# Second layer norm, its transposes and the Wh matmuls: normalisation split between two engines, ReLU moved to the transpose evacuation, PE order interleaved

A Trainium2 kernel in raw Bass, reviewed for correctness before it was run.

## The reference

~~~python
import numpy as np
import jax
import jax.numpy as jnp
def _softmax(x, axis=-1):
    return jax.nn.softmax(x, axis=axis)
def _gelu(x):
    return jax.nn.gelu(x, approximate=True)
def _silu(x):
    return jax.nn.silu(x)
def _sigmoid(x):
    return jax.nn.sigmoid(x)
def _layernorm(x, axis=-1, eps=1e-05):
    m = jnp.mean(x, axis=axis, keepdims=True)
    v = jnp.var(x, axis=axis, keepdims=True)
    return (x - m) / jnp.sqrt(v + eps)
def _scatter_add(tgt, idx, src, axis=0):
    return tgt.at[idx].add(src)
def _segment_sum(src, seg, n):
    return jax.ops.segment_sum(src, seg, n)
kernel_name = 'mk_adj_preln_d2_adj_r2_2d683a'
def setup_inputs(seed: int=0):
    np.random.seed(seed)
    _w = jnp.asarray
    def _rec_inputs():
        import jax
        import jax.numpy as jnp
        _gk = jax.random.key(seed)
        x = -0.000929 + 1 * jax.random.normal(jax.random.fold_in(_gk, 1), (4096, 128), jnp.float32)
        _a = jax.random.bernoulli(jax.random.fold_in(_gk, 2), 0.00390625, (4096, 4096))
        adj = _a.astype(jnp.int32)
        return (x, adj)
    x, adj = _rec_inputs()
    def _L0_gnn_setup():
        import jax
        import jax.numpy as jnp
        import numpy as np
        from jax import lax
        N = 4096
        F = 128
        CHUNK = 64
        key = jax.random.key(seed)
        kx, ka = jax.random.split(key)
        X = jax.random.normal(kx, (N, F), dtype=jnp.float32)
        adj = jax.random.randint(ka, (N, N), 0, 2, dtype=jnp.int32)
        return {'X': X, 'adj': adj}
    _L0_gnn_all = _L0_gnn_setup()
    _L0_gnn_in = {k: v for k, v in _L0_gnn_all.items() if k in ()}
    del _L0_gnn_all
    def _L1_gnn_setup():
        import jax, jax.numpy as jnp
        import numpy as np
        NEG_INF = -9000000000000000.0
        ALPHA = 0.2
        key = jax.random.key(seed)
        k1, k2, k3, k4 = jax.random.split(key, 4)
        N, F_IN, H, D = (4096, 128, 4, 32)
        h = jax.random.normal(k1, (N, F_IN), dtype=jnp.float32)
        adj = jax.random.randint(k2, (N, N), 0, 2, dtype=jnp.int32)
        W = jax.random.normal(k3, (F_IN, H * D), dtype=jnp.float32) * (1.0 / np.sqrt(F_IN))
        a = jax.random.normal(k4, (1, H, 2 * D), dtype=jnp.float32)
        return {'h': h, 'adj': adj, 'W': W, 'a': a}
    _L1_gnn_all = _L1_gnn_setup()
    _L1_gnn_in = {k: v for k, v in _L1_gnn_all.items() if k in ('W', 'a')}
    del _L1_gnn_all
    return {'x': x, 'adj': adj, 'L1_gnn_W': _L1_gnn_in['W'], 'L1_gnn_a': _L1_gnn_in['a']}
def reference(x, adj, L1_gnn_W, L1_gnn_a):
    import jax
    import jax.numpy as jnp
    def _L0_gnn_ref(X, adj):
        import jax
        import jax.numpy as jnp
        import numpy as np
        from jax import lax
        N = 4096
        F = 128
        CHUNK = 64
        neg = jnp.finfo(X.dtype).min
        mask = adj != 0
        n, f = X.shape
        def body(_, mrows):
            vals = jnp.max(jnp.where(mrows[:, :, None], X[None, :, :], neg), axis=1)
            has_nbr = jnp.any(mrows, axis=1)
            return (None, jnp.where(has_nbr[:, None], vals, jnp.zeros((), X.dtype)))
        _, out = lax.scan(body, None, mask.reshape(n // CHUNK, CHUNK, n))
        return out.reshape(n, f)
    def _L1_gnn_ref(h, adj, W, a):
        import jax, jax.numpy as jnp
        import numpy as np
        NEG_INF = -9000000000000000.0
        ALPHA = 0.2
        N = h.shape[0]
        H = a.shape[1]
        D = a.shape[2] // 2
        Wh = (h @ W).reshape(N, H, D)
        a_src = a[0, :, :D]
        a_dst = a[0, :, D:]
        s_src = jnp.einsum('nhd,hd->nh', Wh, a_src)
        s_dst = jnp.einsum('nhd,hd->nh', Wh, a_dst)
        e = s_src[:, None, :] + s_dst[None, :, :]
        e = jnp.where(e >= 0, e, ALPHA * e)
        e = jnp.where(adj[:, :, None] > 0, e, NEG_INF)
        attention = jax.nn.softmax(e, axis=1)
        h_prime = jnp.einsum('ijh,jhd->ihd', attention, Wh)
        return jax.nn.elu(h_prime.reshape(N, H * D))
    h = jnp.maximum(_layernorm(x, axis=-1), 0.0)
    x = x + _L0_gnn_ref(h, adj)
    h = jnp.maximum(_layernorm(x, axis=-1), 0.0)
    x = x + _L1_gnn_ref(h, adj, L1_gnn_W, L1_gnn_a)
    return x
_drawn_inputs = setup_inputs
def setup_inputs(seed=0):
    import zlib
    import numpy as np
    out = dict(_drawn_inputs(seed))
    spreads = {}
    factors = {}
    for name, (base, spread) in spreads.items():
        noise = np.random.default_rng([zlib.crc32(name.encode()), seed]).standard_normal(out[name].shape)
        drawn = base * np.exp(spread * noise) if base else spread * noise
        out[name] = jnp.asarray(drawn.astype(out[name].dtype))
    for name, factor in factors.items():
        out[name] = (out[name] * factor).astype(out[name].dtype)
    return out
~~~

## The kernel before

This version passed the check below.

Parts that the change does not touch are left out, as marked.

~~~python
import numpy as np
import concourse.bass as bass
from concourse import mybir
from contextlib import ExitStack
F32 = mybir.dt.float32
BF16 = mybir.dt.bfloat16
F16 = mybir.dt.float16
I32 = mybir.dt.int32
ALU = mybir.AluOpType
ACT = mybir.ActivationFunctionType
AX = mybir.AxisListType
P = 128
WIN = 4
DIAG = 256.0
SCALE = 4096.0
EPS = 1e-5
ALPHA = 0.2
NEG_INF = 9000000000000000.0
SPREAD = 60.0
LARGEST = 1e6
def hold(engine, semaphore, value, passed):
    engine.wait_ge(semaphore, value)
    engine.sem_inc(passed, 1)
def emit(nc, x_dram, adj_dram, w_dram, a_dram, out_dram):
    N, F = x_dram.shape
    H, D2 = a_dram.shape[1], a_dram.shape[2]
    D = D2 // 2
    NC = N // P
    GW = 512
    NG = N // GW
    GB = GW // P
    E = F + 2 * H
# ... lines 33 to 36 left out
    mask_dram = nc.dram_tensor("mask_t_dram", (N, N), BF16, kind="Internal").ap()
# ... lines 38 to 40 left out
    s_dram = nc.dram_tensor("s_dram", (H, N), F32, kind="Internal").ap()
    ctx = ExitStack()
    def sem(name):
        return ctx.enter_context(nc.semaphore(name))
    with ctx:
        def sb(name, shape, dt, where=ctx):
            return where.enter_context(nc.sbuf_tensor(name, shape, dt))
        banks = [ctx.enter_context(nc.psum_tensor(f"bank{i}", [P, 512], F32)) for i in range(8)]
# ... lines 49 to 59 left out
        def statistics(vec, link, blocks, sqrt_in_ready, sqrt_done, count):
# ... lines 61 to 66 left out
            link(last)
            nc.vector.tensor_scalar(rstd[:, r], mv[:, r, 1], EPS, None, ALU.add).then_inc(sqrt_in_ready, 1)
            link(nc.vector.tensor_scalar(vareps[:, r], mv[:, r, 1], EPS, -0.5, ALU.add, ALU.mult))
            vec.wait_ge(sqrt_done, count)
# ... lines 71 to 82 left out
        with first:
# ... lines 84 to 91 left out
            with scope:
# ... lines 93 to 133 left out
                NU = NG * NC // WIN
                NV = NU // 2
                STEPS = WIN * NU
# ... lines 137 to 141 left out
                LATE = NG + 2
                FREE = NG
# ... lines 144 to 165 left out
                MORE = 2 ** NG
                with nc.Block() as block:
                    @block.sync
                    def _(sp):
# ... lines 170 to 180 left out
                        def count(w, s, q):
# ... lines 182 to 188 left out
                            else:
                                sp.wait_ge(stat, 9 * w + 3)
                                sp.dma_start(maxrow[:], rowmax[:]).then_inc(maxrow_in, 16)
                        sp.dma_start(xs[:, 0:WIN, :], x_view[:, 0:WIN, :]).then_inc(x_in, 16)
                        sp.dma_start(adjs[0][:], adj_tiles(0, 0)).then_inc(adj_in[0], 16)
                        sp.dma_start(xs[:, WIN:NC, :], x_view[:, WIN:NC, :]).then_inc(x_rest_in, 16)
                        sp.dma_start(adjs[1][:], adj_tiles(0, 1)).then_inc(adj_in[1], 16)
                        sp.dma_start(w_ext[:, 0:F], w_dram).then_inc(w_in, 16)
                        sp.wait_ge(a_zero, 1)
                        for k in range(2):
# ... lines 199 to 207 left out
                    def _(act):
                        def convert(v, s, q):
# ... lines 210 to 212 left out
                            wait(act, turned, n - WIN + 1)
                            nc.scalar.copy(adj16[q][:], adjs[s][:, :, q * P:(q + 1) * P]).then_inc(adj16_ready, 1)
                        def mask_out_of_psum(v, s, q):
                            n = WIN * (2 * v + s) + q
                            if q == 0:
                                wait(act, mask_out[s], 16 * v)
                            act.wait_ge(turned, n + 1)
                            nc.scalar.copy(mask_t[s][:, q, :], turn_ps[q % 2]).then_inc(mask_ready, 1)
                        def code_out_of_psum(v, s, q):
                            n = WIN * (2 * v + s) + q
                            wait(act, pick_ready, 2 * (n - 1))
                            wait(act, rest_ready, n - 1)
                            act.wait_ge(coded, n + 1)
                            nc.scalar.copy(code[q % 2][:], code_ps[:]).then_inc(code_ready, 1)
                        def rest_code_out_of_psum(v, s, q):
                            u = 2 * v + s
# ... lines 229 to 232 left out
                            dst = rest_code[:, slot, q, :] if isinstance(slot, int) else \
                                rest_code[:, bass.ds(slot, 1), q, :].rearrange("p o i -> p (o i)")
                            nc.scalar.copy(dst, rest_code_ps[:]).then_inc(rest_code_ready, 1)
                        def later(fn, v, s, q, by):
                            k = WIN * s + q + by
                            if not (isinstance(v, int) and v == NV - 1 and k >= 2 * WIN):
                                fn(v + k // (2 * WIN), k // WIN % 2, k % WIN)
                        def pair(v, between):
                            for s in range(2):
                                for q in range(WIN):
# ... lines 243 to 245 left out
                                    rest_code_out_of_psum(v, s, q)
                        def sqrt(k, blocks):
                            act.wait_ge(var_ready, k + 1)
                            nc.scalar.activation(rstd[:, blocks], rstd[:, blocks], ACT.Sqrt).then_inc(sqrt_done, 1)
                        sqrt(0, slice(0, WIN))
                        for q in range(3):
# ... lines 252 to 258 left out
                    def _(pe):
# ... lines 260 to 275 left out
                        def make_code(v, s, q):
                            n = WIN * (2 * v + s) + q
                            pe.wait_ge(mask_ready, n + 1)
                            wait(pe, code_ready, n)
                            nc.tensor.matmul(code_ps[:], rank_w[:], mask_t[s][:, q, :], start=True, stop=True).then_inc(coded, 1)
                        def make_rest_code(v, s, q):
                            n = WIN * (2 * v + s) + q
# ... lines 283 to 287 left out
                            nc.tensor.matmul(rest_code_ps[:], rank_w[:], rest[q][:], start=(q == 0), stop=True,
                                             skip_group_check=True).then_inc(rest_coded, 1)
                        def near(v, s, q, r):
                            u = 2 * v + s
# ... lines 292 to 376 left out
                    def _(pool):
# ... lines 378 to 387 left out
                        def chunk_steps(c, seen):
# ... lines 389 to 394 left out
                            yield lambda: link(nc.gpsimd.tensor_tensor(hc[:], x_c, flat(mv[:, c, 0:1]).to_broadcast([P, F]), ALU.subtract), 1)
                            yield lambda: link(nc.gpsimd.tensor_tensor(hc[:], hc[:], rstd[:, c].to_broadcast([P, F]), ALU.mult), 2)
                            yield lambda: link(nc.gpsimd.tensor_scalar(hc[:], hc[:], 0.0, SCALE, ALU.max, ALU.mult), 3)
                            yield lambda: link(nc.gpsimd.tensor_copy(flat(hparts[:, c, 0, :]), hc[:]), 4)
                            yield lambda: nc.gpsimd.tensor_tensor(flat(hparts[:, c, 1, :]), hc[:], flat(hparts[:, c, 0, :]),
                                                                  ALU.subtract).then_inc(h_ready, 1)
                        def pair(v, between):
                            end = isinstance(v, int) and v > 0
                            steps = [] if end else list(chunk_steps(WIN + v, 4 * v))
                            for s in range(2):
                                for q in range(WIN):
# ... lines 406 to 409 left out
                                    if k < len(steps):
                                        steps[k]()
                        nc.gpsimd.memset(ident[:], 0.0).then_inc(const_built, 1)
                        nc.gpsimd.memset(rank_w[:], 1.0).then_inc(const_built, 1)
                        pool.wait_ge(const_built, 2)
                        nc.gpsimd.affine_select(out=ident[:], in_=ident[:], compare_op=ALU.not_equal, fill=1.0,
                                                base=0, pattern=[[-1, P]], channel_multiplier=1).then_inc(const_built, 1)
                        nc.gpsimd.affine_select(out=rank_w[:], in_=rank_w[:], compare_op=ALU.is_gt, fill=0.0,
                                                base=0, pattern=[[1, P]], channel_multiplier=-1).then_inc(const_built, 1)
                        pool.wait_ge(const_built, 4)
                        nc.gpsimd.tensor_copy(ident16[:], ident[:]).then_inc(ident_built, 1)
                        nc.gpsimd.affine_select(out=rank_w[:], in_=rank_w[:], compare_op=ALU.not_equal, fill=DIAG,
                                                base=0, pattern=[[1, P]], channel_multiplier=-1).then_inc(rank_built, 1)
# ... lines 423 to 436 left out
                    def _(vec):
# ... lines 438 to 445 left out
                        def leftover_code(t):
                            slot = t % (2 * NG)
                            return rest_code[:, slot, :, :] if isinstance(slot, int) else \
                                rest_code[:, bass.ds(slot, 1), :, :].rearrange("p o q i -> p (o q) i")
                        def bits_value():
# ... lines 451 to 456 left out
                        def max_leftover(t):
                            before = vec.snap(n_over)
                            hold(vec, over_gathered, before + 1, vec_passed)
                            view = at(acc, t % NG, GW)
                            nc.vector.tensor_tensor(view, near_ps[0][:], view, ALU.max).then_inc(over_maxed, 1)
                            vec.reg_add(n_over, n_over, 1)
# ... lines 463 to 488 left out
                        def rest_picks(u, q):
# ... lines 490 to 492 left out
                            slot = u % (2 * NG)
                            src = rest_code[:, slot, q, :] if isinstance(slot, int) else \
                                rest_code[:, bass.ds(slot, 1), q, :].rearrange("p o i -> p (o i)")
                            for r in range(2):
                                nc.vector.tensor_scalar(rest_pick[q % 2][r][:], src, DIAG + r, None, ALU.is_equal
                                                        ).then_inc(rest_pick_ready, 1)
                        def near_max(u, q, r):
                            n = WIN * u + q
                            wait(vec, maxed, 2 * n + r)
                            vec.wait_ge(gathered, 2 * n + r + 1)
                            view = at(acc, u % NG, GW)
                            nc.vector.tensor_tensor(view, near_ps[r][:], view, ALU.max).then_inc(maxed, 1)
                        def rest_max(u, after):
                            view = at(acc, u % NG, GW)
                            for r in range(2):
                                wait(vec, rest_maxed, 2 * u + r)
# ... lines 509 to 541 left out
                        def count(w, s, place):
# ... lines 543 to 547 left out
                            if k == 0:
                                vec.wait_ge(last_in, 16 * NG * (w + 1))
                            else:
                                vec.wait_ge(stat, 9 * w + k)
                            if k == 0:
# ... lines 553 to 567 left out
                            elif k == 7:
                                nc.vector.tensor_reduce(top[:, 0:1], needy[:].rearrange("o k g -> o (k g)"), AX.X, ALU.add
                                                        ).then_inc(stat, 1)
                            else:
                                nc.vector.tensor_copy(need[:], top[:, 0:1]).then_inc(stat, 1)
                        def load(w):
# ... lines 574 to 578 left out
                        statistics(vec, link, window, var_ready, sqrt_done, 1)
                        link(nc.vector.tensor_tensor(h[:], xs[:, 0:WIN, :], mv[:, 0:WIN, 0:1].to_broadcast([P, WIN, F]),
                                                     ALU.subtract))
                        link(nc.vector.tensor_tensor(h[:], h[:], rstd[:, 0:WIN].unsqueeze(2).to_broadcast([P, WIN, F]),
                                                     ALU.mult))
                        link(nc.vector.tensor_scalar(h[:], h[:], 0.0, SCALE, ALU.max, ALU.mult))
                        link(nc.vector.tensor_copy(hparts[:, 0:WIN, 0, :], h[:]))
                        link(nc.vector.tensor_tensor(hparts[:, 0:WIN, 1, :], h[:], hparts[:, 0:WIN, 0, :], ALU.subtract))
                        vec.sem_inc(h_ready, WIN)
                        for g in range(2 * NG):
# ... lines 589 to 604 left out
                            max_leftovers(NG * (NG - 1) + g)
                        taken = vec.snap(n_over)
                        hold(vec, over_maxed, taken + 1, vec_passed)
        second = ExitStack()
        with second:
            wh = sb("wh", [P, NC, E], F32, second)
            h2t = acc
            gmax = sb("gmax", [P, 2 * H], F32, second)
            flag = sb("flag", [P, 1], I32, second)
            scope = ExitStack()
            with scope:
                h2 = sb("h2", [P, NC, F], F32, scope)
                mean_rstd = sb("mean_rstd", [P, NC], F32, scope)
                lmax = sb("lmax", [P, 2 * H], F32, scope)
                test = sb("test", [P, 3], F32, scope)
                spread = sb("spread", [P, H], F32, scope)
                x1_ps, x1_done, stats_ready, h2_ready, h2t_ps, h2t_done = (
                    sem("x1_ps"), sem("x1_done"), sem("stats_ready"), sem("h2_ready"), sem("h2t_ps"), sem("h2t_done"))
                vec2, var2_ready, sqrt2_done, wh_ps, wh_by_vec, wh_by_act = (
                    sem("vec2"), sem("var2_ready"), sem("sqrt2_done"), sem("wh_ps"), sem("wh_by_vec"), sem("wh_by_act"))
                lmax_ready, gmax_ready = sem("lmax_ready"), sem("gmax_ready")
                wt_ps, wt_sb, wa_ps, wa_sb = sem("wt_ps"), sem("wt_sb"), sem("wa_ps"), sem("wa_sb")
                NW = NC // 2
                WV = 10
                HB = NC // 2
                HG = NG // 2
                with nc.Block() as block:
                    @block.tensor
                    def _(pe):
                        for g in range(NG):
                            if g >= 4:
                                pe.wait_ge(x1_done, g - 3)
                            for k in range(GB):
                                b = GB * g + k
                                last = nc.tensor.transpose(banks[g % 4][:, k * P:(k + 1) * P], acc[:, b * P:(b + 1) * P],
                                                           ident[:])
                            last.then_inc(x1_ps, 1)
                            if g == 3:
                                pe.wait_ge(w_in, 16)
                                nc.tensor.transpose(banks[4][:, 0:P], w_ext[:, 0:F], ident[:]).then_inc(wt_ps, 1)
                        pe.wait_ge(wt_sb, 1)
                        pe.wait_ge(a_in, 16 * 2 * H)
                        nc.tensor.matmul(banks[5][:, 0:2 * H], wt[:], a_diag[:], start=True, stop=True).then_inc(wa_ps, 1)
                        pe.wait_ge(x1_done, NG)
                        pe.wait_ge(wa_sb, 1)
                        for half in range(2):
                            for g in range(half * HG, (half + 1) * HG):
                                pe.wait_ge(h2_ready, GB * (g + 1))
                                if g >= 4:
                                    pe.wait_ge(h2t_done, g - 3)
                                for k in range(GB):
                                    last = nc.tensor.transpose(banks[4 + g % 4][:, k * P:(k + 1) * P],
                                                               h2[:, GB * g + k, :], ident[:])
                                last.then_inc(h2t_ps, 1)
                            for w in range(half * NW // 2, (half + 1) * NW // 2):
                                pe.wait_ge(h2t_done, (2 * w) // GB + 1)
                                if w >= 4:
                                    if w - 4 < WV:
                                        pe.wait_ge(wh_by_vec, w - 3)
                                    else:
                                        pe.wait_ge(wh_by_act, w - 3 - WV)
                                for k in range(2):
                                    c = 2 * w + k
                                    last = nc.tensor.matmul(banks[w % 4][:, k * E:(k + 1) * E], h2t[:, c * P:(c + 1) * P],
                                                            w_ext[:], start=True, stop=True)
                                last.then_inc(wh_ps, 1)
                    def copy_wh(engine_copy, w):
                        return engine_copy(wh[:, 2 * w:2 * w + 2, :],
                                           banks[w % 4][:, 0:2 * E].rearrange("p (k e) -> p k e", e=E))
                    @block.vector
                    def _(vec):
                        link = linker(vec, vec2)
                        for half in range(2):
                            r = slice(half * HB, (half + 1) * HB)
                            for g in range(half * HG, (half + 1) * HG + 1):
                                if g < (half + 1) * HG:
                                    vec.wait_ge(x1_ps, g + 1)
                                    view = xs[:, GB * g:GB * (g + 1), :]
                                    nc.vector.scalar_tensor_tensor(view, banks[g % 4][:].rearrange("p (b f) -> p b f", f=F),
                                                                   1.0 / SCALE, view, ALU.mult, ALU.add).then_inc(x1_done, 1)
                                if g > half * HG:
                                    vec.wait_ge(x1_done, g)
                                    for b in range(GB * (g - 1), GB * g):
                                        nc.vector.bn_stats(stats[:, b, :], xs[:, b, :]).then_inc(stats_ready, 1)
                            for b in range(half * HB, (half + 1) * HB):
                                vec.wait_ge(stats_ready, b + 1)
                                last = nc.vector.bn_aggr(mv[:, b, :], stats[:, b, :])
                            link(last)
                            nc.vector.tensor_scalar(rstd[:, r], mv[:, r, 1], EPS, None, ALU.add).then_inc(var2_ready, 1)
                            link(nc.vector.tensor_scalar(vareps[:, r], mv[:, r, 1], EPS, -0.5, ALU.add, ALU.mult))
                            vec.wait_ge(sqrt2_done, half + 1)
                            link(nc.vector.reciprocal(rstd[:, r], rstd[:, r]))
                            link(nc.vector.tensor_tensor(vareps[:, r], vareps[:, r], rstd[:, r], ALU.mult))
                            link(nc.vector.tensor_tensor(vareps[:, r], vareps[:, r], rstd[:, r], ALU.mult))
                            link(nc.vector.scalar_tensor_tensor(rstd[:, r], vareps[:, r], 1.5, rstd[:, r], ALU.add, ALU.mult))
                            nc.vector.scalar_tensor_tensor(mean_rstd[:, r], mv[:, r, 0], -1.0, rstd[:, r],
                                                           ALU.mult, ALU.mult).then_inc(var2_ready, 1)
                        for w in range(WV):
                            vec.wait_ge(wh_ps, w + 1)
                            copy_wh(nc.vector.tensor_copy, w).then_inc(wh_by_vec, 1)
                        vec.wait_ge(wh_by_vec, WV)
                        vec.wait_ge(wh_by_act, NW - WV)
                        dst = wh[:, :, F + H:E].rearrange("p c h -> p h c")
                        link(nc.vector.tensor_reduce(lmax[:, 0:H], dst, AX.X, ALU.max))
                        link(nc.vector.tensor_reduce(lmax[:, H:2 * H], dst, AX.X, ALU.min, negate=True))
                        vec.sem_inc(lmax_ready, 1)
                        vec.wait_ge(gmax_ready, 1)
                        link(nc.vector.tensor_tensor(spread[:], gmax[:, 0:H], gmax[:, H:2 * H], ALU.add))
                        link(nc.vector.tensor_reduce(test[:, 0:1], spread[:], AX.X, ALU.max))
                        link(nc.vector.tensor_reduce(test[:, 1:2], gmax[:], AX.X, ALU.max))
                        link(nc.vector.tensor_scalar(test[:, 0:1], test[:, 0:1], SPREAD, None, ALU.is_le))
                        link(nc.vector.tensor_scalar(test[:, 1:2], test[:, 1:2], LARGEST, None, ALU.is_le))
                        link(nc.vector.tensor_tensor(flag[:], test[:, 0:1], test[:, 1:2], ALU.mult))
                    @block.scalar
                    def _(act):
                        act.wait_ge(wt_ps, 1)
                        nc.scalar.copy(wt[:], banks[4][:, 0:P]).then_inc(wt_sb, 1)
                        def sqrt(half):
                            r = slice(half * HB, (half + 1) * HB)
                            act.wait_ge(var2_ready, 2 * half + 1)
                            nc.scalar.activation(rstd[:, r], rstd[:, r], ACT.Sqrt).then_inc(sqrt2_done, 1)
                        sqrt(0)
                        act.wait_ge(wa_ps, 1)
                        nc.scalar.copy(w_ext[:, F:E], banks[5][:, 0:2 * H]).then_inc(wa_sb, 1)
                        for half in range(2):
                            act.wait_ge(var2_ready, 2 * half + 2)
                            def normalise(b):
                                nc.scalar.activation(h2[:, b, :], xs[:, b, :], ACT.Relu, bias=mean_rstd[:, b:b + 1],
                                                     scale=rstd[:, b:b + 1]).then_inc(h2_ready, 1)
                            for g in range(half * HG, (half + 1) * HG + 1):
                                if g < (half + 1) * HG:
                                    for b in range(GB * g, GB * (g + 1)):
                                        normalise(b)
                                if g == 2:
                                    sqrt(1)
                                if g > half * HG:
                                    act.wait_ge(h2t_ps, g)
                                    nc.scalar.copy(h2t[:, (g - 1) * GW:g * GW], banks[4 + (g - 1) % 4][:]).then_inc(h2t_done, 1)
                        for w in range(WV, NW):
                            act.wait_ge(wh_ps, w + 1)
                            copy_wh(nc.scalar.copy, w).then_inc(wh_by_act, 1)
                    @block.gpsimd
                    def _(pool):
                        pool.wait_ge(lmax_ready, 1)
                        nc.gpsimd.partition_all_reduce(gmax[:], lmax[:], P, bass.bass_isa.ReduceOp.max).then_inc(gmax_ready, 1)
            narrow = nc.values_load(flag[0:1, 0:1], min_val=0, max_val=1)
            v = dict(locals())
            with nc.If(narrow == 1):
                factored_attention(nc, sem, sb, banks, v)
            with nc.Else():
                general_attention(nc, sem, sb, banks, v)
def factored_attention(nc, sem, sb, banks, v):
    N, F, H, D, NC, NG, GW, GB, E = (v[k] for k in ("N", "F", "H", "D", "NC", "NG", "GW", "GB", "E"))
    wh, h2t, xs, w_ext, gmax = v["wh"], v["h2t"], v["xs"], v["w_ext"], v["gmax"]
    mask_dram, out_dram = v["mask_dram"], v["out_dram"]
    NP = H // 2
    C1 = D + 1
    C3 = 3 * C1
    CG = 2 * C3
    CM = 2 * C3 + 2
    CV = 4 * C3 + 2
    OB = (0, 3 * C3 + 2)
    OD = (C3, 2 * C3 + 2)
    OG = (0, 2 * C3 + 2)
    PIECE = 8
    NPC = NC // PIECE
    NGB = 8
    BIG = float(2 ** 30)
    out_view = out_dram.rearrange("(b p) f -> p b f", p=P)
    mask_view = mask_dram.rearrange("(c p) i -> p c i", p=P)
    scope = ExitStack()
    with scope:
        vals = sb("vals", [P, NC * NP, CV], BF16, scope)
        ndcol = sb("ndcol", [P, NC, H], F32, scope)
        dbig = sb("dbig", [P, NC, H], F32, scope)
        amul = sb("amul", [P, NC, H], F32, scope)
        cmul = sb("cmul", [P, NC, H], F32, scope)
        mean = sb("mean", [P, F], F32, scope)
        mask = sb("mask", [P, NC, GW], BF16, scope)
        srow = sb("srow", [P, H, GW], F32, scope)
        mask_in = [sem(f"mask_in{i}") for i in range(NPC)]
        srow_in = [sem(f"srow_in{a}") for a in range(NP)]
        s_dram = v["s_dram"]
        def load(sp, g, p):
            sp.dma_start(mask[:, p * PIECE:(p + 1) * PIECE, :],
                         mask_view[:, p * PIECE:(p + 1) * PIECE, bass.ts(g, GW)]).then_inc(mask_in[p], 16)
        def rows(sp, g, a):
            sp.dma_start(srow[:, 2 * a:2 * a + 2, :],
                         s_dram[2 * a:2 * a + 2, bass.ts(g, GW)].partition_broadcast(P)).then_inc(srow_in[a], 16)
        prep = ExitStack()
        with prep:
# ... lines 796 to 805 left out
            full, full_by_pool, high_done, second_ready, mid_done = (
                sem(n) for n in ("full", "full_by_pool", "high_done", "second_ready", "mid_done"))
            s_rows = h2t[0:H, :]
            NQ = 4
            QC = NC // NQ
# ... lines 811 to 825 left out
            with nc.Block() as block:
                @block.sync
                def _(sp):
# ... lines 829 to 833 left out
                    for a in range(NP):
                        rows(sp, 0, a)
                @block.tensor
                def _(pe):
                    for g in range(NG):
                        if g >= 4:
                            pe.wait_ge(s_sb, g - 3)
                        nc.tensor.matmul(banks[4 + g % 4][0:H, :], w_ext[:, F:F + H], h2t[:, g * GW:(g + 1) * GW],
                                         start=True, stop=True).then_inc(s_ps, 1)
                    pe.wait_ge(ones_ready, 1)
                    for c in range(NC):
                        last = nc.tensor.matmul(banks[0][:, 0:F], ones[:], wh[:, c, 0:F], start=(c == 0), stop=(c == NC - 1))
                    last.then_inc(mean_ps, 1)
                @block.gpsimd
# ... lines 848 to 857 left out
                def _(act):
# ... lines 859 to 861 left out
                    for g in range(NG):
                        act.wait_ge(s_ps, g + 1)
                        nc.scalar.copy(s_rows[:, g * GW:(g + 1) * GW], banks[4 + g % 4][0:H, :]).then_inc(s_sb, 1)
                    def high(i, q):
                        if i == 0:
                            act.wait_ge(full, 2 * (q + 1))
                        else:
                            act.wait_ge(full_by_pool, 2 * (q + 1))
                        for k in range(2):
                            src, dst = piece(i, q, k, 0)
                            nc.scalar.copy(dst, src).then_inc(high_done, 1)
                    def middle(i, q, n):
                        for k in range(2):
                            act.wait_ge(second_ready, 2 * n + k + 1)
                            src, dst = piece(i, q, k, 1)
                            nc.scalar.copy(dst, src).then_inc(mid_done, 1)
                    order = [(0, q) for q in range(NQ)] + [(1, q) for q in range(NQ)]
                    for n in range(2 * NQ + 1):
# ... lines 880 to 891 left out
                def _(vec):
# ... lines 893 to 897 left out
                    dmax = gmax[:, 0:H].unsqueeze(1).to_broadcast([P, NC, H])
                    link(nc.vector.tensor_tensor(bexp[:], wh[:, :, F + H:E], dmax, ALU.subtract))
                    link(nc.vector.tensor_scalar(dexp[:], bexp[:], ALPHA, None, ALU.mult))
                    vec.sem_inc(exp_in, 2)
# ... lines 902 to 909 left out
                    link(nc.vector.tensor_tensor(zm[:], z0[:], z5[:], ALU.max))
                    link(nc.vector.tensor_tensor(amul[:], z0[:], zm[:], ALU.subtract))
                    link(nc.vector.tensor_tensor(cmul[:], z5[:], zm[:], ALU.subtract))
                    vec.sem_inc(exp_in, 2)
                    def second(i, q, n):
                        for k in range(2):
                            vec.wait_ge(high_done, 2 * n + k + 1)
                            src, dst = piece(i, q, k, 0)
                            nc.vector.tensor_tensor(src, src, dst, ALU.subtract).then_inc(second_ready, 1)
                    def third(i, q, n):
                        for k in range(2):
                            vec.wait_ge(mid_done, 2 * n + k + 1)
                            src, dst = piece(i, q, k, 1)
                            last = nc.vector.tensor_tensor(piece(i, q, k, 2)[1], src, dst, ALU.subtract)
                        return last
                    order = [(0, q) for q in range(NQ)] + [(1, q) for q in range(NQ)]
# ... lines 926 to 932 left out
                    vec.wait_ge(mean_done, 1)
        step = [sb(f"step{i}", [P, GW], BF16, scope) for i in range(8)]
        hmat = [sb(f"hmat{i}", [P, GW], BF16, scope) for i in range(NGB)]
        own = sb("own", [P, GB, 2 * CG], F32, scope)
        all_ = sb("all", [P, GB, CM], F32, scope)
# ... lines 938 to 951 left out
        U = 2 * NC
        def by_group(t, g):
            return t[:, g * GB:(g + 1) * GB, :] if isinstance(g, int) else t[:, bass.ts(g, GB), :]
        def sums(ops, link, g, a):
            for k in range(2):
                h = 2 * a + k
                ob = OB[k] if k == 0 else OB[k] - 2
                od = OD[k] if k == 0 else OD[k] - 2
                md = k * (C3 + 2)
                bs, ds = bsum[:, :, k, :], dsum[:, :, k, :]
                sum_d = ds[:, :, 0:C1]
                link(ops.tensor_tensor(bs, own[:, :, ob + 2 * C1:ob + C3], own[:, :, ob + C1:ob + 2 * C1], ALU.add))
                link(ops.tensor_tensor(bs, bs, own[:, :, ob:ob + C1], ALU.add))
                link(ops.tensor_tensor(ds, all_[:, :, md:md + C3], own[:, :, od:od + C3], ALU.subtract))
                link(ops.tensor_tensor(sum_d, sum_d, ds[:, :, C1:2 * C1], ALU.add))
                link(ops.tensor_tensor(sum_d, sum_d, ds[:, :, 2 * C1:C3], ALU.add))
# ... lines 968 to 982 left out
        def elu_parts(ops, engine, link, g):
            link(ops.tensor_scalar(neg[:], o[:], 0.0, None, ALU.min))
            engine.sem_inc(neg_ready, 1)
            link(ops.tensor_scalar(o[:], o[:], 0.0, -1.0, ALU.max, ALU.add))
            link(ops.tensor_tensor(o[:], o[:], by_group(xs, g), ALU.add))
        LSUM = 2 * 8 + 1 + 2 * 3
        LPG = 2 * (LSUM + 2) + 4
        by_act = [(c, k) for c in range(NC) for k in range(2) if k == 1 or c % 2 == 1]
        NS = len(by_act)
        assert NS % len(step) == 0
        with nc.Block() as block:
# ... lines 994 to 1038 left out
            def _(act):
                act.sem_inc(cleared, 6)
                def steps(g, s, a, n, first):
# ... lines 1042 to 1044 left out
                    if not first or n >= len(step):
                        before_c, before_k = by_act[n - len(step)]
                        act.wait_ge(hmat_ready, U * s + 2 * before_c + before_k + 1 - (U if n < len(step) else 0))
                    nc.scalar.activation(step[n % len(step)][:], srow[:, 2 * a + k, :], ACT.Relu,
                                         bias=dbig[:, c, 2 * a + k:2 * a + k + 1], scale=BIG).then_inc(step_ready, 1)
                def clear(s):
                    act.wait_ge(fin_free, s + 1)
                    hold(act, swept, s + 1, apass)
                    for b in range(GB):
                        nc.scalar.copy(own[:, b, :], banks[b][:, 0:2 * CG]).then_inc(cleared, 1)
                    for b in range(2):
                        nc.scalar.copy(all_[:, 2 * b:2 * b + 2, :],
# ... lines 1057 to 1117 left out
            def _(pool):
# ... lines 1119 to 1126 left out
                def wait(semaphore, value, static):
                    pool.wait_ge(semaphore, value) if static else hold(pool, semaphore, value, ppass)
                def finish(g, a, s, base, static):
                    link = linked(base, static)
# ... lines 1131 to 1155 left out
def general_attention(nc, sem, sb, banks, v):
    N, F, H, D, NC, NG, GW, GB, E = (v[k] for k in ("N", "F", "H", "D", "NC", "NG", "GW", "GB", "E"))
# ... lines 1158 to 1160 left out
    with scope:
# ... lines 1162 to 1178 left out
        VL = 3 + 6 * H + 3
        with nc.Block() as block:
# ... lines 1181 to 1189 left out
            def _(pe):
                pe.wait_ge(wrep_ready, 1)
                for h in range(H):
                    for g in range(NG):
# ... lines 1194 to 1196 left out
                        nc.tensor.matmul(banks[n % 4][:], wrep[:, h, :], h2t[:, g * GW:(g + 1) * GW],
                                         start=True, stop=True).then_inc(drow_ps, 1)
                pe.wait_ge(drow_done, NG * H)
                with pe.Fori(0, NC) as b:
# ... lines 1201 to 1217 left out
            def _(act):
                for n in range(NG * H):
                    act.wait_ge(drow_ps, n + 1)
                    nc.scalar.copy(drow[:, n // NG, (n % NG) * GW:(n % NG + 1) * GW], banks[n % 4][:]).then_inc(drow_done, 1)
                with act.Fori(0, NC) as b:
                    for h in range(H):
# ... lines 1224 to 1227 left out
                        for g in range(NG):
                            act.wait_ge(p_ps, NG * i + g + 1)
                            if h > 0 and g == 0:
                                act.wait_ge(pv, i)
                            nc.scalar.copy(pt[:, g * GW:(g + 1) * GW], banks[g % 2][:]).then_inc(p_evac, 1)
                    act.wait_ge(s_elu, b + 1)
                    nc.scalar.activation(neg[:], neg[:], ACT.Exp).then_inc(elu_exp, 1)
            @block.vector
            def _(vec):
                nc.vector.tensor_copy(wrep[:], w_ext[:, F + H:E].unsqueeze(2).to_broadcast([P, H, P])).then_inc(wrep_ready, 1)
                vec.wait_ge(drow_done, NG * H)
                vec.sem_inc(arow_free, 1)
# ... lines 1240 to 1273 left out
_INS = ["x", "adj", "L1_gnn_W", "L1_gnn_a"]
def kernel(**inputs):
# ... lines 1276 to 1281 left out
    for name in _INS:
        a = _np.ascontiguousarray(inputs[name])
        arrays[f"in_{name}"] = a
        args.append(nc.dram_tensor(f"in_{name}", a.shape, _mybir.dt.from_np(a.dtype), kind="ExternalInput").ap())
    out = nc.dram_tensor("out_x", inputs["x"].shape, _mybir.dt.float32, kind="ExternalOutput").ap()
# ... lines 1287 to 1290 left out
~~~

## The change

The change shortens the phase that normalises x, transposes it and multiplies it by the extended weights. The Scalar engine keeps normalising the first 16 blocks. The Vector engine normalises the last 16 with a single `tensor_scalar` (subtract mean, multiply by rstd), and the ReLU is applied when the transposed group leaves PSUM. The Tensor engine interleaves the Wh matmuls of the first half with the transposes of the second half, so it need not wait for a whole half at a time.

~~~diff
--- before.py
+++ after.py
@@ -646,29 +646,36 @@
                         pe.wait_ge(a_in, 16 * 2 * H)
                         nc.tensor.matmul(banks[5][:, 0:2 * H], wt[:], a_diag[:], start=True, stop=True).then_inc(wa_ps, 1)
                         pe.wait_ge(x1_done, NG)
                         pe.wait_ge(wa_sb, 1)
-                        for half in range(2):
-                            for g in range(half * HG, (half + 1) * HG):
-                                pe.wait_ge(h2_ready, GB * (g + 1))
-                                if g >= 4:
-                                    pe.wait_ge(h2t_done, g - 3)
-                                for k in range(GB):
-                                    last = nc.tensor.transpose(banks[4 + g % 4][:, k * P:(k + 1) * P],
-                                                               h2[:, GB * g + k, :], ident[:])
-                                last.then_inc(h2t_ps, 1)
-                            for w in range(half * NW // 2, (half + 1) * NW // 2):
-                                pe.wait_ge(h2t_done, (2 * w) // GB + 1)
-                                if w >= 4:
-                                    if w - 4 < WV:
-                                        pe.wait_ge(wh_by_vec, w - 3)
-                                    else:
-                                        pe.wait_ge(wh_by_act, w - 3 - WV)
-                                for k in range(2):
-                                    c = 2 * w + k
-                                    last = nc.tensor.matmul(banks[w % 4][:, k * E:(k + 1) * E], h2t[:, c * P:(c + 1) * P],
-                                                            w_ext[:], start=True, stop=True)
-                                last.then_inc(wh_ps, 1)
+                        def turn_h2(g):
+                            pe.wait_ge(h2_ready, GB * (g + 1))
+                            if g >= 4:
+                                pe.wait_ge(h2t_done, g - 3)
+                            for k in range(GB):
+                                last = nc.tensor.transpose(banks[4 + g % 4][:, k * P:(k + 1) * P],
+                                                           h2[:, GB * g + k, :], ident[:])
+                            last.then_inc(h2t_ps, 1)
+                        def make_wh(w):
+                            pe.wait_ge(h2t_done, (2 * w) // GB + 1)
+                            if w >= 4:
+                                if w - 4 < WV:
+                                    pe.wait_ge(wh_by_vec, w - 3)
+                                else:
+                                    pe.wait_ge(wh_by_act, w - 3 - WV)
+                            for k in range(2):
+                                c = 2 * w + k
+                                last = nc.tensor.matmul(banks[w % 4][:, k * E:(k + 1) * E], h2t[:, c * P:(c + 1) * P],
+                                                        w_ext[:], start=True, stop=True)
+                            last.then_inc(wh_ps, 1)
+                        for g in range(HG):
+                            turn_h2(g)
+                        for g in range(HG, NG):
+                            turn_h2(g)
+                            for w in range(2 * (g - HG), 2 * (g - HG) + 2):
+                                make_wh(w)
+                        for w in range(NW // 2, NW):
+                            make_wh(w)
                     def copy_wh(engine_copy, w):
                         return engine_copy(wh[:, 2 * w:2 * w + 2, :],
                                            banks[w % 4][:, 0:2 * E].rearrange("p (k e) -> p k e", e=E))
                     @block.vector
@@ -696,10 +703,14 @@
                             link(nc.vector.reciprocal(rstd[:, r], rstd[:, r]))
                             link(nc.vector.tensor_tensor(vareps[:, r], vareps[:, r], rstd[:, r], ALU.mult))
                             link(nc.vector.tensor_tensor(vareps[:, r], vareps[:, r], rstd[:, r], ALU.mult))
                             link(nc.vector.scalar_tensor_tensor(rstd[:, r], vareps[:, r], 1.5, rstd[:, r], ALU.add, ALU.mult))
-                            nc.vector.scalar_tensor_tensor(mean_rstd[:, r], mv[:, r, 0], -1.0, rstd[:, r],
-                                                           ALU.mult, ALU.mult).then_inc(var2_ready, 1)
+                            if half == 0:
+                                nc.vector.scalar_tensor_tensor(mean_rstd[:, r], mv[:, r, 0], -1.0, rstd[:, r],
+                                                               ALU.mult, ALU.mult).then_inc(var2_ready, 1)
+                        for b in range(HB, NC):
+                            nc.vector.tensor_scalar(h2[:, b, :], xs[:, b, :], mv[:, b, 0:1], rstd[:, b:b + 1],
+                                                    ALU.subtract, ALU.mult).then_inc(h2_ready, 1)
                         for w in range(WV):
                             vec.wait_ge(wh_ps, w + 1)
                             copy_wh(nc.vector.tensor_copy, w).then_inc(wh_by_vec, 1)
                         vec.wait_ge(wh_by_vec, WV)
@@ -725,22 +736,25 @@
                             nc.scalar.activation(rstd[:, r], rstd[:, r], ACT.Sqrt).then_inc(sqrt2_done, 1)
                         sqrt(0)
                         act.wait_ge(wa_ps, 1)
                         nc.scalar.copy(w_ext[:, F:E], banks[5][:, 0:2 * H]).then_inc(wa_sb, 1)
-                        for half in range(2):
-                            act.wait_ge(var2_ready, 2 * half + 2)
-                            def normalise(b):
+                        act.wait_ge(var2_ready, 2)
+                        def normalise(g):
+                            for b in range(GB * g, GB * (g + 1)):
                                 nc.scalar.activation(h2[:, b, :], xs[:, b, :], ACT.Relu, bias=mean_rstd[:, b:b + 1],
                                                      scale=rstd[:, b:b + 1]).then_inc(h2_ready, 1)
-                            for g in range(half * HG, (half + 1) * HG + 1):
-                                if g < (half + 1) * HG:
-                                    for b in range(GB * g, GB * (g + 1)):
-                                        normalise(b)
-                                if g == 2:
-                                    sqrt(1)
-                                if g > half * HG:
-                                    act.wait_ge(h2t_ps, g)
-                                    nc.scalar.copy(h2t[:, (g - 1) * GW:g * GW], banks[4 + (g - 1) % 4][:]).then_inc(h2t_done, 1)
+                        def turned_group(g):
+                            act.wait_ge(h2t_ps, g + 1)
+                            nc.scalar.activation(h2t[:, g * GW:(g + 1) * GW], banks[4 + g % 4][:], ACT.Relu
+                                                 ).then_inc(h2t_done, 1)
+                        for g in range(HG):
+                            normalise(g)
+                            if g == 2:
+                                sqrt(1)
+                            if g > 0:
+                                turned_group(g - 1)
+                        for g in range(HG - 1, NG):
+                            turned_group(g)
                         for w in range(WV, NW):
                             act.wait_ge(wh_ps, w + 1)
                             copy_wh(nc.scalar.copy, w).then_inc(wh_by_act, 1)
                     @block.gpsimd
~~~

## The check

The check is the build for the chip, then a run in the instruction-level simulator with its race detector on. The run must end, and the outputs must be finite and agree with the reference within bounds. The ways it can end:

A. it passes
B. a data race: two accesses to the same memory (SBUF, PSUM or DRAM) that nothing orders, a PSUM bank conflict among them
C. a semaphore race: a wait that different increments can meet, or an increment or clear that is not ordered with a wait and can change what the wait sees
D. deadlock or hang: instructions wait on each other for ever, whether the build finds the cycle, the simulator stops, or the run times out
E. NaN or inf turns up in an output or on the way
F. wrong values: finite, but they differ from the reference by more than the check allows
G. a read of memory that was never written or still holds another tile's data, or an access out of bounds
H. the build refuses the kernel: no space, an operand or instruction that the hardware rules do not allow, or a check of the builder such as low-precision accumulation
I. the chip stops the program with an error

## The review, before the run

With these shapes NC=32, NG=8, GB=4, HG=4, HB=16, NW=16, WV=10 and E=136.

**`h2_ready` (least trust).** Before, only the Scalar engine incremented it, block by block in order, so `pe.wait_ge(h2_ready, GB * (g + 1))` named exact blocks. Now there are two producers. The Scalar engine adds 16 in `normalise` for blocks 0..15. The Vector engine adds 16 in `for b in range(HB, NC)` for blocks 16..31. The PE still treats the sum as a prefix count.

That is sound only if every Vector increment follows all 16 Scalar increments. The Scalar order is normalise(0); normalise(1), turned_group(0); normalise(2), `sqrt(1)`, turned_group(1); normalise(3), turned_group(2).

The Vector loop is released by `vec.wait_ge(sqrt2_done, half + 1)` with value 2, which comes from `sqrt(1)`. At that point only 12 Scalar increments are guaranteed. Blocks 12..15 come later, behind turned_group(1). The Vector engine waits on nothing else from the Scalar engine before its 16 increments.

So `turn_h2(3)`, which waits for 16, can be met by blocks 16..19 or by any mixture with 12..15. It would then transpose `h2[:, 12..15, :]` with nothing ordering those reads after the Scalar writes.

The timing favours the bad order. After `sqrt(1)` the Scalar engine copies a 512-column group and then runs four activations with two pointer operands each. By the ScalarE page of the Trainium skill, that is roughly 0.6 µs followed by about 0.4 µs per block. The Vector engine needs four linked [128,16] operations and then about 0.13–0.2 µs per block, so its increments overlap or precede those of normalise(3). `h2` is fresh in this scope, so the early read could also see unwritten bytes. The ambiguous wait comes before that read.

Waits for 4, 8 and 12 are safe, because the Vector engine cannot begin until normalise(2) and `sqrt(1)` are done. The wait for 32 needs every increment.

**`var2_ready`.** The increments are now 1 and 2 (half 0) and 3 (half 1). The waits are 1, 2 and 3 (`2 * half + 1` with half=1). The removed fourth increment has no waiter left. `mean_rstd` for blocks 16..31 is no longer written, and `normalise` reads only 0..15. Safe.

**Vector operands.** `rstd` is closed by `link(...)` before the new loop. `mv` and `xs` were written on the same engine and waited for through `link(last)` and `x1_done`. The two [P,1] scalars come from tiles handled as fp32, and all operands start at partition 0. Safe.

**Banks 4..7.** `turn_h2(g)` for g>=4 waits `h2t_done >= g-3`, the evacuation of the same bank. The earlier uses for wt and wa are closed by `wt_sb` and `wa_sb`. Safe.

**Banks 0..3.** `make_wh` follows `x1_done >= NG`. For w>=4 it waits on the copy of w-4: `wh_by_vec` 1..10 for w=4..13, then `wh_by_act` 1 and 2 for w=14 and 15. Safe.

**`h2t`.** It shares storage with `acc`, whose transposes are finished by `x1_done >= NG`. `make_wh(w)` waits `h2t_done >= w//2 + 1`. Only the Scalar engine increments that semaphore, in group order. Safe.

**Deadlock.** PE `make_wh(4)` waits for Vector copy 0, which needs `wh_ps >= 1` from `make_wh(0)` earlier in PE order. The Vector engine reaches its copies without needing later PE work. Scalar `turned_group(7)` needs `turn_h2(7)`, which needs `wh_by_vec >= 2` through `make_wh(5)`. No cycle found.

**Numerics.** ReLU after the transpose equals ReLU before it. On the first half it is applied twice, which changes nothing. (x−mean)·rstd matches the old scale-and-bias form to rounding.

**Build.** The shapes match the old copy, and Relu is already used in this block. Nothing looks refusable.

The only suspicion left open is `h2_ready`. The detector could report it as the ambiguous wait or as the unordered read of `h2`. The wait comes first.

A 4%, B 17%, C 71%, D 1%, E 1%, F 2%, G 3%, H 1%, I 0%.

Forecast: C

## The result

The version failed with a semaphore race.

~~~text
SemaphoreRace: PE (I-8122) waits for semaphore $149 h2_ready >= 16, which can be met by Activation (I-8442) (incremented it to 13), Activation (I-8443) (incremented it to 14), Activation (I-8444) (incremented it to 15), Activation (I-8445) (incremented it to 16) and also by DVE (I-8359) (incremented it to 17), DVE (I-8360) (incremented it to 18), DVE (I-8361) (incremented it to 19), DVE (I-8362) (incremented it to 20), DVE (I-8363) (incremented it to 21), DVE (I-8364) (incremented it to 22), DVE (I-8365) (incremented it to 23), DVE (I-8366) (incremented it to 24), DVE (I-8367) (incremented it to 25), DVE (I-8368) (incremented it to 26), DVE (I-8369) (incremented it to 27), DVE (I-8370) (incremented it to 28), DVE (I-8371) (incremented it to 29), DVE (I-8372) (incremented it to 30): on hardware the wait may pass after either.
~~~

## The repair

A later version passed the same check. Against the failing version:

~~~diff
--- before.py
+++ after.py
@@ -612,20 +612,21 @@
             gmax = sb("gmax", [P, 2 * H], F32, second)
             flag = sb("flag", [P, 1], I32, second)
             scope = ExitStack()
             with scope:
                 h2 = sb("h2", [P, NC, F], F32, scope)
                 mean_rstd = sb("mean_rstd", [P, NC], F32, scope)
                 lmax = sb("lmax", [P, 2 * H], F32, scope)
                 test = sb("test", [P, 3], F32, scope)
                 spread = sb("spread", [P, H], F32, scope)
-                x1_ps, x1_done, stats_ready, h2_ready, h2t_ps, h2t_done = (
-                    sem("x1_ps"), sem("x1_done"), sem("stats_ready"), sem("h2_ready"), sem("h2t_ps"), sem("h2t_done"))
+                x1_ps, x1_done, stats_ready, h2t_ps, h2t_done = (
+                    sem("x1_ps"), sem("x1_done"), sem("stats_ready"), sem("h2t_ps"), sem("h2t_done"))
+                h2_by_act, h2_by_vec = sem("h2_by_act"), sem("h2_by_vec")
                 vec2, var2_ready, sqrt2_done, wh_ps, wh_by_vec, wh_by_act = (
                     sem("vec2"), sem("var2_ready"), sem("sqrt2_done"), sem("wh_ps"), sem("wh_by_vec"), sem("wh_by_act"))
                 lmax_ready, gmax_ready = sem("lmax_ready"), sem("gmax_ready")
                 wt_ps, wt_sb, wa_ps, wa_sb = sem("wt_ps"), sem("wt_sb"), sem("wa_ps"), sem("wa_sb")
                 NW = NC // 2
                 WV = 10
                 HB = NC // 2
                 HG = NG // 2
                 with nc.Block() as block:
@@ -642,19 +643,22 @@
                             if g == 3:
                                 pe.wait_ge(w_in, 16)
                                 nc.tensor.transpose(banks[4][:, 0:P], w_ext[:, 0:F], ident[:]).then_inc(wt_ps, 1)
                         pe.wait_ge(wt_sb, 1)
                         pe.wait_ge(a_in, 16 * 2 * H)
                         nc.tensor.matmul(banks[5][:, 0:2 * H], wt[:], a_diag[:], start=True, stop=True).then_inc(wa_ps, 1)
                         pe.wait_ge(x1_done, NG)
                         pe.wait_ge(wa_sb, 1)
                         def turn_h2(g):
-                            pe.wait_ge(h2_ready, GB * (g + 1))
+                            if g < HG:
+                                pe.wait_ge(h2_by_act, GB * (g + 1))
+                            else:
+                                pe.wait_ge(h2_by_vec, GB * (g + 1 - HG))
                             if g >= 4:
                                 pe.wait_ge(h2t_done, g - 3)
                             for k in range(GB):
                                 last = nc.tensor.transpose(banks[4 + g % 4][:, k * P:(k + 1) * P],
                                                            h2[:, GB * g + k, :], ident[:])
                             last.then_inc(h2t_ps, 1)
                         def make_wh(w):
                             pe.wait_ge(h2t_done, (2 * w) // GB + 1)
                             if w >= 4:
@@ -703,19 +707,19 @@
                             link(nc.vector.reciprocal(rstd[:, r], rstd[:, r]))
                             link(nc.vector.tensor_tensor(vareps[:, r], vareps[:, r], rstd[:, r], ALU.mult))
                             link(nc.vector.tensor_tensor(vareps[:, r], vareps[:, r], rstd[:, r], ALU.mult))
                             link(nc.vector.scalar_tensor_tensor(rstd[:, r], vareps[:, r], 1.5, rstd[:, r], ALU.add, ALU.mult))
                             if half == 0:
                                 nc.vector.scalar_tensor_tensor(mean_rstd[:, r], mv[:, r, 0], -1.0, rstd[:, r],
                                                                ALU.mult, ALU.mult).then_inc(var2_ready, 1)
                         for b in range(HB, NC):
                             nc.vector.tensor_scalar(h2[:, b, :], xs[:, b, :], mv[:, b, 0:1], rstd[:, b:b + 1],
-                                                    ALU.subtract, ALU.mult).then_inc(h2_ready, 1)
+                                                    ALU.subtract, ALU.mult).then_inc(h2_by_vec, 1)
                         for w in range(WV):
                             vec.wait_ge(wh_ps, w + 1)
                             copy_wh(nc.vector.tensor_copy, w).then_inc(wh_by_vec, 1)
                         vec.wait_ge(wh_by_vec, WV)
                         vec.wait_ge(wh_by_act, NW - WV)
                         dst = wh[:, :, F + H:E].rearrange("p c h -> p h c")
                         link(nc.vector.tensor_reduce(lmax[:, 0:H], dst, AX.X, ALU.max))
                         link(nc.vector.tensor_reduce(lmax[:, H:2 * H], dst, AX.X, ALU.min, negate=True))
                         vec.sem_inc(lmax_ready, 1)
@@ -735,19 +739,19 @@
                             act.wait_ge(var2_ready, 2 * half + 1)
                             nc.scalar.activation(rstd[:, r], rstd[:, r], ACT.Sqrt).then_inc(sqrt2_done, 1)
                         sqrt(0)
                         act.wait_ge(wa_ps, 1)
                         nc.scalar.copy(w_ext[:, F:E], banks[5][:, 0:2 * H]).then_inc(wa_sb, 1)
                         act.wait_ge(var2_ready, 2)
                         def normalise(g):
                             for b in range(GB * g, GB * (g + 1)):
                                 nc.scalar.activation(h2[:, b, :], xs[:, b, :], ACT.Relu, bias=mean_rstd[:, b:b + 1],
-                                                     scale=rstd[:, b:b + 1]).then_inc(h2_ready, 1)
+                                                     scale=rstd[:, b:b + 1]).then_inc(h2_by_act, 1)
                         def turned_group(g):
                             act.wait_ge(h2t_ps, g + 1)
                             nc.scalar.activation(h2t[:, g * GW:(g + 1) * GW], banks[4 + g % 4][:], ACT.Relu
                                                  ).then_inc(h2t_done, 1)
                         for g in range(HG):
                             normalise(g)
                             if g == 2:
                                 sqrt(1)
                             if g > 0:
~~~

## Why

**The fault.** The change gave the semaphore `h2_ready` two producers and left its waiter as it was.
- The Scalar engine increments it in `normalise(g)` for g = 0..3, which covers blocks 0..15.
- The Vector engine increments it in `for b in range(HB, NC)`, which covers blocks 16..31.
- The PE waits with `pe.wait_ge(h2_ready, GB * (g + 1))` and then reads blocks 4g..4g+3. That treats the total as a count of blocks finished in index order.

With one engine incrementing in block order this held. With two it holds only if all 16 Scalar increments come before the first Vector increment.

**What the code orders.** The Scalar loop runs normalise(0), normalise(1), turned_group(0), normalise(2), `sqrt(1)`, turned_group(1), normalise(3). The Vector loop is released by `vec.wait_ge(sqrt2_done, half + 1)` with value 2, which `sqrt(1)` supplies. So 12 Scalar increments are certain before that loop starts. The four of normalise(3) come after `sqrt(1)`, and nothing orders them against the Vector's sixteen.

**How the message arises.** The waits on `h2_ready` are 4, 8, ..., 32, so `h2_ready >= 16` is the one in `turn_h2(3)`. Twelve increments are fixed as Scalar's, so the values 13 to 16 that the tool gives to Activation are blocks 12..15 of normalise(3). In this run the Scalar engine got there first and the Vector engine counted on from 17. The detector objects because four Vector increments could equally have raised 12 to 16. `turn_h2(3)` could then transpose `h2[:, 12..15, :]` before the Scalar engine has written it.

The waits for 20, 24 and 28 are ambiguous too: each could be met by 12 Scalar increments and 8, 12 or 16 Vector ones. The blocks they guard are written all the same: the Scalar engine adds at most 16, so 20, 24 and 28 imply at least 4, 8 and 12 Vector increments, in block order. The early read is at 16. The waits for 4, 8 and 12 are sound, and 32 needs every increment.

**The repair.** It replaces `h2_ready` by `h2_by_act` and `h2_by_vec`. `turn_h2` now waits `h2_by_act` for 4..16 when `g < HG`, and `h2_by_vec` with `GB * (g + 1 - HG)`, again 4..16, otherwise. Each semaphore has one producer that increments in block order, so a value again names exact blocks.

This is a cure: each transpose group now waits for the writes it reads. It also removes the ambiguity at 20, 24 and 28. Every changed line belongs to this split.

The rest of the first change stays and passes: the Vector `tensor_scalar`, ReLU at the PSUM evacuation, `mean_rstd` for the first half only, and the interleaved `make_wh` order. Making the Vector engine wait for 16 before its loop would also fix the order, possibly at the cost of a stall; not run.

**Not settled.** The message names 14 of the 16 Vector increments (17 to 30) and does not show why it leaves out the last two. No run shows the bad order or its wrong values.

## On a chip

It could do harm: if Vector increments meet the wait for 16 first, the PE can transpose some or all of blocks 12..15 of `h2` before they are written, and their rows of Wh would come out wrong. This rests on the code, and on the Trainium skill's "Trainium Architecture — The Big Picture", which says the engines run independently and are synchronised only by semaphores. The tool says "on hardware the wait may pass after either", but no chip run is shown.

## The review in hindsight

The forecast was right, and the deciding step was to ask what the Vector loop waits for: "At that point only 12 Scalar increments are guaranteed." That turned a shared counter into one specific bad wait, `turn_h2(3)` for 16, which is the one reported. The review also saw that the ambiguous wait comes before the unordered read, and so chose between B and C correctly.

Two flaws are real. "The timing favours the bad order" is not borne out: in the run the Scalar engine reached 13 to 16 before the Vector engine reached 17. The estimate was not needed: the detector reported the missing order although the Scalar engine got there first. And the review cleared the waits for 4, 8, 12 and 32 but never worked out 20, 24 and 28, which different increments can also meet, though the blocks they guard are written by then.

## What to carry to other kernels

When work that one engine did is split between two, look at every semaphore the old producer incremented. A `wait_ge` for less than the full total that reads it as "blocks up to here are done" needs one producer that increments in block order, or an order that puts the increments it counts before every increment it does not count. Find the last point at which the second producer provably waits for the first, and count the increments on each side of it. Giving each producer its own semaphore and waiting on the one that wrote the data removed the ambiguity here; check as well that each producer's increments land in the order the count assumes. A run that happened to go in the intended order does not show that the order is enforced.
